# A change to a kernel

A Trainium2 kernel in raw Bass. Each change is traced through the code before it is run; then its result is given, and at the end why.

## The inputs

From the reference program:

~~~python
kernel_name = 'mk_decoder_preln_d2_seqx_r8_8986c2'
~~~

The reference program's inputs, by name, type and shape:

~~~text
x: float32 [4, 256, 256]
ctx_2048: float32 [4, 1601, 256]
L0_attn_Wq: float32 [2048, 256]
L0_attn_Wk: float32 [2048, 256]
L0_attn_Wv: float32 [2048, 256]
L0_attn_Wg: float32 [2048, 256]
L0_attn_Wo: float32 [256, 2048]
L0_attn_Ws1: float32 [16, 256]
L0_attn_Ws2: float32 [1024, 16]
L0_attn_bs2: float32 [1024]
L0_attn_g_norm_weight: float32 [128]
L0_xattn_q_w: float32 [256, 256]
L0_xattn_q_b: float32 [256]
L0_xattn_k_w: float32 [256, 256]
L0_xattn_k_b: float32 [256]
L0_xattn_v_w: float32 [256, 256]
L0_xattn_v_b: float32 [256]
L0_xattn_k_img_w: float32 [256, 256]
L0_xattn_k_img_b: float32 [256]
L0_xattn_v_img_w: float32 [256, 256]
L0_xattn_v_img_b: float32 [256]
L0_xattn_o_w: float32 [256, 256]
L0_xattn_o_b: float32 [256]
L0_xattn_norm_q_w: float32 [256]
L0_xattn_norm_k_w: float32 [256]
L0_xattn_norm_k_img_w: float32 [256]
L0_ffn_gate_w: float32 [256, 8]
L0_ffn_base_gate_up: float32 [256, 1024]
L0_ffn_base_down: float32 [512, 256]
L0_ffn_expert_gate_up: float32 [8, 256, 1024]
L0_ffn_expert_down: float32 [8, 512, 256]
L1_attn_W_attn: float32 [256, 768]
L1_attn_W_proj: float32 [256, 256]
L1_attn_lambda_q1: float32 [256]
L1_attn_lambda_k1: float32 [256]
L1_attn_lambda_q2: float32 [256]
L1_attn_lambda_k2: float32 [256]
L1_ffn_gate_w: float32 [704, 256]
L1_ffn_up_w: float32 [704, 256]
L1_ffn_down_w: float32 [256, 704]
L1_ffn_gate_s: float32 [704]
L1_ffn_up_s: float32 [704]
L1_ffn_down_s: float32 [256]
~~~

## The kernel

This version passes the check below. Parts that the changes do not touch are left out, as marked.

~~~python
from contextlib import ExitStack
import numpy as np
import concourse.bass as bass
from concourse import mybir
F32 = mybir.dt.float32
BF16 = mybir.dt.bfloat16
I32 = mybir.dt.int32
U32 = mybir.dt.uint32
ALU = mybir.AluOpType
ACT = mybir.ActivationFunctionType
AX = mybir.AxisListType
P = 128
B, T, D = 4, 256, 256
NT = B * T // P
DC = D // P
TB = T // P
HEADS = 16
CTX = 1601
IMG = 257
TXT = CTX - IMG
BANK = 512
# ... lines 22 to 27 left out
HD = D // HEADS
K_PARTS = (0, 1, 0, 2, 1, 0)
Q_PARTS = (0, 0, 1, 0, 1, 2)
STACK = HD * len(K_PARTS)
UNIT = HEADS // DC
GROUP = 4
VW = HD + 1
EXPERTS = 8
# ... lines 36 to 43 left out
def const_layout():
    at, n = {}, 0
    for name, w in (("ident", P), ("causal", 3 * P), ("ones", P), ("cos", T), ("sin", T),
                    ("aug", CTX), ("pen_q", 2 * 400), ("pen_k", 3 * T), ("after", 3 * T),
# ... lines 48 to 51 left out
def const_table():
# ... lines 53 to 67 left out
    aug = np.zeros((P, CTX), np.float32)
# ... lines 69 to 72 left out
    key = np.arange(CTX)
    q = np.arange(T)
    hidden = key[None, :] > q[:, None] + (CTX - T)
    pen = np.where(hidden, np.float32(FAR), np.float32(0.0))
    last = pen[:, CTX - 400:]
# ... lines 78 to 80 left out
    for j in range(3):
        k0 = (10 + j) * P
        k1 = min(k0 + P, CTX)
# ... lines 84 to 87 left out
    fl = np.full((T,), MASKED * np.sqrt(HD), np.float32)
# ... lines 89 to 91 left out
    r = np.arange(P) % HD
    put("lam", np.stack([(r < HD // 2) * 1.0, (r >= HD // 2) * -1.0], 1).astype(np.float32))
    return c
class Lane:
    def __init__(self, sem):
        self.sem, self.count, self.todo, self.seen = sem, 0, [], {}
    def wait(self, *after):
        for token in after:
            if token is None or token == ():
# ... lines 101 to 105 left out
            if self.seen.get(id(sem), 0) < n:
                self.seen[id(sem)] = n
                self.todo.append(lambda e, sem=sem, n=n: e.wait_ge(sem, n))
    def __call__(self, emit, *after):
        self.wait(*after)
        self.count += 1
        self.todo.append(lambda e: emit(e).then_inc(self.sem, 1))
        return (self.sem, self.count)
    def dma(self, out, in_, done, *after):
        self.wait(*after)
        done[1] += 16
        self.todo.append(lambda e: e.dma_start(out, in_).then_inc(done[0], 16))
        return (done[0], done[1])
# ... lines 119 to 121 left out
class Ring:
    def __init__(self, buffers):
        self.buffers, self.free, self.n = buffers, [()] * len(buffers), 0
        self.held = [False] * len(buffers)
    def ready(self):
        return not self.held[self.n % len(self.buffers)]
    def take(self):
        i = self.n % len(self.buffers)
        assert not self.held[i]
        self.held[i] = True
        self.n += 1
        return i, self.buffers[i], self.free[i]
    def give(self, i, *tokens):
        self.held[i] = False
        self.free[i] = list(tokens)
def build(nc, a, out, layers=6, start=0):
    whole = ExitStack()
    with whole:
        sem_n = [0]
        def sem(name):
            return whole.enter_context(nc.semaphore(name))
        pe, act, dve, pool, sp = (Lane(sem(f"{n}_done")) for n in ("pe", "act", "dve", "pool", "sp"))
        lanes = (pe, act, dve, pool, sp)
# ... lines 145 to 147 left out
        def dma_sem(name):
            s = [sem(name), 0]
            all_dma.append(s)
            return s
        def barrier():
# ... lines 153 to 155 left out
            for s in all_dma:
                free_sems.append(s)
            all_dma.clear()
        free_sems = []
        def load_sem(name):
            if free_sems:
                s = free_sems.pop()
                all_dma.append(s)
                return s
            return dma_sem(name)
        def alloc(ctx, name, shape, dt=F32):
            return ctx.enter_context(nc.sbuf_tensor(name, shape, dt))
        x = alloc(whole, "x", [P, NT, D])
        hT = alloc(whole, "hT", [P, DC, B * T])
# ... lines 170 to 177 left out
        x_in = sp.dma(x[:], a["x"].rearrange("(n p) d -> p n d", p=P), s_x)
# ... lines 179 to 231 left out
        def slot_attention(h_ready):
            with ExitStack() as ctx:
                def sb(name, shape, dt=F32):
                    return alloc(ctx, "gsa_" + name, shape, dt)
                HT = HEADS * DK
                G8 = 8
                wq, wk, wv, wg = (sb(n, [P, DC, HT]) for n in ("wq", "wk", "wv", "wg"))
                wo = sb("wo", [P, HEADS, D])
                ws1 = sb("ws1", [P, DC, RANK])
                ws2 = sb("ws2", [P, HEADS * SLOTS])
# ... lines 242 to 255 left out
                mx, ssum = sb("mx", [P, TB, G8]), Ring([sb(f"ssum{i}", [P, TB, HEADS]) for i in range(2)])
# ... lines 257 to 259 left out
                ss = Ring([sb("ss0", [P, TB, HEADS])])
                og = Ring([sb("og0", [P, TB, HT])])
                rr, rt, rv = sb("rr", [P, TB, HEADS]), sb("rt", [P, TB, HEADS]), sb("rv", [P, TB, HEADS])
                ogT = Ring([sb(f"ogT{i}", [P, HEADS, P]) for i in range(1)])
                loads = {}
                def load(lane, key, dst, src):
                    loads[key] = lane.dma(dst, src, load_sem(f"gsa_{key}"))
                load(sp, "ws1", ws1[:], a["Ws1T"].rearrange("(c p) n -> p c n", p=P))
# ... lines 268 to 271 left out
                loads["ws2"] = sp.dma(ws2[0:RANK + 1, :], a["Ws2T"], load_sem("gsa_ws2"), zero_ws2)
                load(sp, "wv", wv[:], a["WvT"].rearrange("(c p) n -> p c n", p=P))
                load(act, "wq", wq[:], a["WqT"].rearrange("(c p) n -> p c n", p=P))
                load(sp, "wk", wk[:], a["WkT"].rearrange("(c p) n -> p c n", p=P))
# ... lines 276 to 278 left out
                load(sp, "wg", wg[:], a["WgT"].rearrange("(c p) n -> p c n", p=P))
                load(sp, "wo", wo[:], a["WoT"].rearrange("(h p) n -> p h n", p=P))
# ... lines 281 to 289 left out
                def running_sums(b, g):
# ... lines 291 to 309 left out
                    for i in range(TB):
# ... lines 311 to 313 left out
                        cj, cb, cfree = clip.take()
                        c = dve(lambda e, ps=ps, cb=cb: e.tensor_scalar(cb[:], ps, CLAMP, -CLAMP, ALU.min, ALU.max), t, cfree)
                        front.give(j, c)
                        x_ = act(lambda e, cb=cb, i=i: e.activation(eb[:, i, :], cb[:], ACT.Exp), c, ef)
                        clip.give(cj, x_)
                        es_ready.append(x_)
                        yield
                    for i in range(TB):
# ... lines 322 to 329 left out
                        enz_ready.append(r)
                        yield
                    info.update(es=(ei, eb, es_ready), enz=(zi, zb, enz_ready))
                def slots_and_values(b, g):
# ... lines 334 to 338 left out
                    for hp in range(0, G8 // 2, 2):
# ... lines 340 to 346 left out
                        cj, cb, cfree = clip.take()
                        c = dve(lambda e, ps=ps, cb=cb: e.tensor_scalar(cb[:], ps, CLAMP, -CLAMP, ALU.min, ALU.max), t, cfree)
                        front.give(j, c)
                        x_ = act(lambda e, cb=cb, hp=hp: e.activation(
                            tb[:, hp:hp + 2, :], cb[:].rearrange("p (i t) -> p i t", i=2), ACT.Exp), c, tf)
                        clip.give(cj, x_)
                        esT_ready.append(x_)
                        yield
                    if g == HEADS // G8 - 1:
                        u.give(ui, t)
                    for i in range(TB):
                        for f in range(0, G8 * DK, BANK):
# ... lines 359 to 368 left out
                            v_ready.append(r)
                            yield
                    info.update(esT=(ti, tb, esT_ready), v=(vi, vb, v_ready))
                def scores(b, g):
# ... lines 373 to 377 left out
                    def project(h):
                        j, ps, free = front.take()
                        def mm(e, ps=ps):
                            for s, w in enumerate((wq, wk)):
# ... lines 382 to 422 left out
                    for k in range(G8 + 2):
                        if k < G8:
                            q[k] = project(g * G8 + k)
                        if 1 <= k <= G8:
                            s[k - 1] = score(g * G8 + k - 1, *q.pop(k - 1))
                        if k >= 2:
                            info["ok"] = slot(g * G8 + k - 2, *s.pop(k - 2))
# ... lines 430 to 451 left out
                def outputs(b, g):
# ... lines 453 to 461 left out
                    for hp in range(g * G8 // 2, (g + 1) * G8 // 2):
# ... lines 463 to 476 left out
                        for s in range(2):
# ... lines 478 to 486 left out
                            ws.append((wi, wb, r))
# ... lines 488 to 497 left out
                        k = act(lambda e, gp=gp, tb=tb: e.activation(tb[:], gp, ACT.Tanh, scale=0.5), t, tf)
# ... lines 499 to 530 left out
                    if g == HEADS // G8 - 1:
# ... lines 532 to 539 left out
                        for i in range(TB):
                            o4 = ogb[:, i, :].rearrange("p (h d) -> p h d", h=HEADS)
                            n = [dve(lambda e, i=i, o4=o4, h4=h4: e.tensor_tensor(
                                o4[:, h4:h4 + 4], o4[:, h4:h4 + 4], rr[:, i, h4:h4 + 4].unsqueeze(2).broadcast_to([P, 4, DK]), ALU.mult),
                                k, og_last) for h4 in range(0, HEADS, 4)]
# ... lines 545 to 547 left out
                            for h4 in range(0, HEADS, 4):
# ... lines 549 to 554 left out
                                cp.append(act(lambda e, ps=ps, ob=ob, h4=h4: e.copy(
# ... lines 556 to 558 left out
                            tail.append(t)
                            j, ps, free = back.take()
                            def mm(e, ps=ps, ob=ob):
                                for h in range(HEADS):
                                    m = e.matmul(ps[:, 0:D], ob[:, h, :], wo[:, h, :], start=(h == 0), stop=(h == HEADS - 1))
# ... lines 564 to 573 left out
                order = [(b, g) for b in range(B) for g in range(HEADS // G8)]
                softmaxed = set()
                LAG = 6
                def back_stream():
                    for n, unit in enumerate(order):
                        while unit not in softmaxed:
                            yield "held"
                        if n + 1 < len(order):
# ... lines 582 to 585 left out
                for _ in running_sums(*order[0]):
                    pass
                for n, unit in enumerate(order):
                    ahead = [slots_and_values(*unit)]
                    if n + 1 < len(order):
                        ahead.append(running_sums(*order[n + 1]))
                    while not (esT.ready() and v.ready() and sm.ready()):
                        next(behind)
                    for _ in scores(*unit):
                        if ahead and next(ahead[0], "end") == "end":
                            ahead.pop(0)
                        for _ in range(2):
                            next(behind, None)
                    for left in ahead:
                        for _ in left:
                            next(behind, None)
                    softmaxed.add(unit)
                for _ in behind:
                    pass
                barrier()
        def split(ps, p0, p1, p2, r, free, *after):
            k0 = act(lambda e: e.copy(p0, ps), free, *after)
            k1 = dve(lambda e: e.tensor_tensor(r, ps, p0, ALU.subtract), k0, free)
            k2 = dve(lambda e: e.tensor_copy(p1, r), k1, free)
            k3 = pool(lambda e: e.tensor_tensor(p2, r, p1, ALU.subtract), k2)
            return k1, k3
        def store_q(tag, parts, *after):
            dram = nc.dram_tensor(f"{tag}_q_parts", (3, D, B * T), BF16, kind="Internal").ap()
            done = load_sem(f"{tag}_qparts")
            for p in range(3):
# ... lines 616 to 638 stand in the diff
                self.rest = sb("rest", [P, TB, 2, UNIT])
                self.negf = sb("negf", [P, TB, 2, UNIT])
                self.neg = sb("neg", [P, TB, 2, 3, UNIT], BF16)
                self.negT = Ring([sb(f"negT{i}", [2 * 3 * UNIT, TB, P], BF16) for i in range(2)])
                self.e = Ring([sb(f"e{i}", [P, GROUP, T]) for i in range(3)])
                self.accs = Ring([sb(f"accs{i}", [P, BANK]) for i in range(2)])
                self.rec = sb("rec", [P, 2 * TB, GROUP])
                self.part_att = sb("part_att", [P, 2 * TB, GROUP, VW])
                self.att = Ring([sb(f"att{i}", [P, TB, D]) for i in range(2)])
                self.free_max = ()
                self.att_of, self.att_ready = {}, {}
                self.exp_banks = Ring([banks[0], banks[1]])
                self.acc_bank = Ring([bank[4]])
                self.work = Ring(bank[5:8])
                aug = sb("aug", [P, keys])
                lo = at["aug"][0]
                row = STACK if sets == 2 else STACK + 6
                aug_in = act.dma(aug[STACK:STACK + 3 * sets, :], a["consts"][row:row + 3 * sets, lo:lo + keys], load_sem(f"{tag}_aug"))
                aug_bf = sb("aug_bf", [P, keys], BF16)
                rows = slice(STACK, STACK + 3 * sets)
                aug_cast = dve(lambda e: e.tensor_copy(aug_bf[rows], aug[rows]), aug_in)
                self.kst_aug = [act.dma(t[rows], aug_bf[rows].unsqueeze(1).broadcast_to([3 * sets, UNIT, keys]),
                                        load_sem(f"{tag}_aug{i}"), aug_cast) for i, t in enumerate(self.kst.buffers)]
# ... lines 662 to 665 left out
                self.k_in_dram = {}
                self.v_of = {}
            def store_k(self, b, pi, parts, *after):
                for c in range(DC):
                    t = sp.dma(self.k_dram[b, c].rearrange("q p k -> p q k"), parts[:, :, c, :], self.pw_sem, *after)
                self.parts.give(pi, t)
                self.k_in_dram[b] = t
            def load_unit(self, b, c):
                ki, kb, kf = self.kst.take()
                qi, qb, qf = self.qst.take()
                for s, p in enumerate(K_PARTS):
                    k_in = sp.dma(kb[s * HD:(s + 1) * HD], self.k_dram[b, c, p].rearrange("(h r) k -> r h k", r=HD),
                                  self.k_sem[ki], self.k_in_dram[b], kf)
                for s, p in enumerate(Q_PARTS):
                    q_in = sp.dma(qb[s * HD:(s + 1) * HD],
                                  self.q_dram[p, c * P:(c + 1) * P, b * T:(b + 1) * T].rearrange("(h r) t -> r h t", r=HD),
                                  self.q_sem[qi], self.q_stored, qf)
                self.units[b, c] = dict(ki=ki, kb=kb, k_in=k_in, qi=qi, qb=qb, q_in=q_in)
            def maxima(self, b, c):
# ... lines 685 to 687 left out
                for h in range(UNIT):
                    for i in range(TB):
                        for n, (lo, hi) in enumerate(self.chunks):
                            j, ps, free = self.work.take()
                            pen = self.masked and hi == self.keys
# ... lines 693 to 701 left out
                            red.append(r)
                            yield
                pm, top = self.part_max, self.top
                nc_ = len(self.chunks)
                split_at = nc_ - 1 if self.sets == 2 else nc_
                k = [dve(lambda e: e.tensor_reduce(top[:, :, 0, :], pm[:, :, :, 0:split_at], AX.X, ALU.max), red, self.free_max)]
                if self.sets == 2:
                    k.append(dve(lambda e: e.tensor_copy(top[:, :, 1, :], pm[:, :, :, nc_ - 1]), red))
                if self.masked:
                    k = [dve(lambda e, i=i: e.tensor_scalar(top[:, i, 0, :], top[:, i, 0, :], self.floor[:, i:i + 1], None, ALU.max), k)
                         for i in range(TB)]
                S = self.sets
# ... lines 714 to 721 left out
                if self.masked:
                    u["em"] = self.em.take()
                    emi, emb, emf = u["em"]
                    k_ = act(lambda e: e.activation(emb[:], negf[:, :, 0, :], ACT.Exp, bias=self.masked_bias[:, 0:1], scale=self.scale), u["top_ready"], emf, self.bias_ready)
# ... lines 726 to 741 left out
                for s in range(3 * S):
                    n_in = sp.dma(qb[STACK + s:STACK + s + 1], nb[s * UNIT:(s + 1) * UNIT].rearrange("h i t -> h (i t)"),
# ... lines 744 to 747 left out
            def exps(self, b, c):
# ... lines 749 to 754 left out
                def sums(hg, n, ei, eb, ready):
# ... lines 756 to 758 left out
                    rows, use = self.tiles[n][1], self.tiles[n][2]
                    def mm(e, ps=ps, n=n, eb=eb, hg=hg):
                        for (r0, r1, s, first, last) in use:
                            for h in range(GROUP):
                                m = e.matmul(ps[32 * h:32 * h + VW, s * T:(s + 1) * T], vb[r0:r1, n, c * UNIT + hg * GROUP + h, :],
                                             eb[r0:r1, h, :], start=first, stop=last, skip_group_check=True)
# ... lines 765 to 767 left out
                    if n == self.nk - 1:
                        self.side.append(self.finish(b, c, hg, aj, ps, t))
                        self.step()
                for hg, n in work:
                    k0, rows, _ = self.tiles[n]
                    j, bb, free = self.exp_banks.take()
                    pen = self.masked and n >= 10
# ... lines 775 to 786 left out
                    x_ = act(lambda e, bb=bb, eb=eb, rows=rows: e.activation(
                        eb[0:rows].rearrange("p h t -> p (h t)"), bb[0:rows].rearrange("p a b -> p (a b)"), ACT.Exp, scale=self.scale), t, ef)
# ... lines 789 to 799 left out
            def finish(self, b, c, hg, aj, ps, t):
                S = self.sets
# ... lines 802 to 818 left out
                cols = slice(c * P + hg * GROUP * HD, c * P + (hg + 1) * GROUP * HD)
                dst = ab[:, :, cols].rearrange("p i (h w) -> p i h w", h=GROUP)
                rb = rec.unsqueeze(3).broadcast_to([P, S * TB, GROUP, HD])
                pa = self.part_att[:, 0:S * TB]
                if self.masked:
                    u = self.units[b, c]
                    heads = slice(c * UNIT + hg * GROUP, c * UNIT + (hg + 1) * GROUP)
                    cb = self.hid_of[b]
                    emb = u["em"][1][:, :, hg * GROUP:(hg + 1) * GROUP].unsqueeze(3).broadcast_to([P, TB, GROUP, VW])
                    k = pool(lambda e: e.tensor_tensor(pa, cb[1][:, :, heads, :], emb, ALU.mult), u["em_ready"], cb[2], self.pa_free)
                    k = dve(lambda e: e.tensor_tensor(pa, pa, f4[:, :, :, 0:VW], ALU.add), k, t)
                    self.work.give(j, k)
                    k = dve(lambda e: e.reciprocal(rec, pa[:, :, :, HD]), k)
                    k = dve(lambda e: e.tensor_tensor(dst, pa[:, :, :, 0:HD], rb, ALU.mult), k, af)
# ... lines 833 to 837 left out
                k = dve(lambda e: e.reciprocal(rec, f4[:, :, :, HD]), t, self.pa_free)
                if S == 1:
                    k = dve(lambda e: e.tensor_tensor(dst, f4[:, :, :, 0:HD], rb, ALU.mult), k, af)
                    self.work.give(j, k)
                    self.pa_free = k
                else:
                    k = dve(lambda e: e.tensor_tensor(pa[:, :, :, 0:HD], f4[:, :, :, 0:HD], rb, ALU.mult), k)
                    self.work.give(j, k)
                    k = pool(lambda e: e.tensor_tensor(dst, pa[:, 0:TB, :, 0:HD], pa[:, TB:2 * TB, :, 0:HD], ALU.add), k, af)
# ... lines 847 to 849 left out
            def step(self):
                for g in list(self.side):
                    if next(g, "end") == "end":
                        self.side.remove(g)
            def drive(self, prep, deliver, can_prep, early=None):
                order = [(b, c) for b in range(B) for c in range(DC)]
                def background():
                    for b, c in order[1:]:
# ... lines 858 to 860 left out
                        if c == DC - 1 and b + 1 < B:
# ... lines 862 to 878 left out
                for _ in range(self.lead):
                    next(bg)
                for _ in self.maxima(0, 0):
                    pass
                for n, (b, c) in enumerate(order):
                    if early and c == 0 and 0 < b < B - 1:
                        early(b + 1)
                    owed = 0.0
                    for _ in self.exps(b, c):
                        self.step()
                        owed += self.pace / 2
                        while owed >= 1:
                            owed -= 1
                            if next(bg, None) == "held":
                                owed = 0.0
                    while n + 1 < len(order) and order[n + 1] not in ready:
                        if next(bg, None) == "held":
                            self.step()
                    if c == DC - 1:
                        self.vaug.give(self.v_of[b][0], (pe.sem, pe.count))
                        self.side.append(deliver(b))
                while self.side:
                    self.step()
        def to_columns(A, ab, ai, ready, wo, wo_ready, b, bias=None):
# ... lines 903 to 905 left out
            for i in range(TB):
# ... lines 907 to 914 left out
                cps.append(cp)
# ... lines 916 to 918 left out
            for i in range(TB):
# ... lines 920 to 924 left out
                t = pe(mm, cps, wo_ready, free)
                n = b * TB + i
                k = x_ready[n]
                if bias is not None:
                    k = pool(lambda e, n=n: e.tensor_tensor(x[:, n, :], x[:, n, :], bias, ALU.add), k, wo_ready)
                x_ready[n] = dve(lambda e, ps=ps, n=n: e.tensor_tensor(x[:, n, :], x[:, n, :], ps[:, 0:D], ALU.add), t, k)
                A.work.give(j, x_ready[n])
                yield
            aT.give(ti, t)
        def cross_attention(h_ready):
            tiles = [(n * P, P, [(0, P, 0, n == 0, False)]) for n in range(TXT // P)]
            mixed = TXT - TXT // P * P
            tiles.append((TXT // P * P, mixed + 1, [(0, mixed, 0, False, True), (mixed, mixed + 1, 1, True, False)]))
            for n in range(2):
                tiles.append((TXT + 1 + n * P, P, [(0, P, 1, False, n == 1)]))
# ... lines 940 to 946 stand in the diff
                A.pace, A.delay, A.lead = 3.6, 16, 28
                wkv = [sb(f"wkv{s}", [P, DC, 2 * D]) for s in range(2)]
                wo = sb("wo", [P, DC, D])
                bo = sb("bo", [P, D])
                wq, bq, nq = sb("wq", [P, DC, D]), sb("bq", [P, D]), sb("nq", [P, D])
                bkv = [sb(f"bkv{s}", [P, 2 * D]) for s in range(2)]
                nk = [sb(f"nk{s}", [P, D]) for s in range(2)]
                sw, s_wq = load_sem("xa_w"), load_sem("xa_wq")
                act.dma(bq[:], a["xa_q_b"].partition_broadcast(P), s_wq)
                act.dma(nq[:], a["xa_norm_q_w"].partition_broadcast(P), s_wq)
                q_in = sp.dma(wq[:], a["xa_q_w"].rearrange("(c p) n -> p c n", p=P), s_wq)
                for s, t in enumerate(("", "_img")):
                    for i, kv in enumerate(("k", "v")):
                        sp.dma(wkv[s][:, :, i * D:(i + 1) * D], a[f"xa_{kv}{t}_w"].rearrange("(c p) n -> p c n", p=P), sw)
                        act.dma(bkv[s][:, i * D:(i + 1) * D], a[f"xa_{kv}{t}_b"].partition_broadcast(P), sw)
                    act.dma(nk[s][:], a[f"xa_norm_k{t}_w"].partition_broadcast(P), sw)
                act.dma(bo[:], a["xa_o_b"].partition_broadcast(P), sw)
                w_in = sp.dma(wo[:], a["xa_o_w"].rearrange("(c p) n -> p c n", p=P), sw)
                NKT = len(tiles)
                ctxT = Ring([sb("ctxT", [P, DC, CTX])])
                c_sem = [load_sem(f"xa_ctxT{i}") for i in range(1)]
# ... lines 968 to 970 left out
                r1 = Ring([sb(f"r1{i}", [P, DC, P]) for i in range(2)])
# ... lines 972 to 974 left out
                def fetch(b):
                    ci, cb, cf = ctxT.take()
                    c_of[b] = ci, cb, act.dma(cb[:], a["ctxT_split"][b].rearrange("(c p) k -> p c k", p=P), c_sem[ci], cf)
                def to_queries():
                    q, ks, kq = kk, [], ss_one
                    for n in range(NT):
# ... lines 981 to 989 left out
                        ks.append(kq)
# ... lines 991 to 996 left out
                    pi, pb, pf = A.parts.take()
                    done = []
                    for n in range(NT):
# ... lines 1000 to 1005 left out
                        ri, rb, rf = r1.take()
                        p3 = ps[:, 0:D].rearrange("p (c t) -> p c t", c=DC)
                        pp = [pb[:, i, :, n * P:(n + 1) * P] for i in range(3)]
                        kr, kd = split(p3, *pp, rb[:], rf, t)
                        A.work.give(j, kr)
                        r1.give(ri, kd)
                        done.append(kd)
                    state["kk_free"] = t
                    A.q_dram, A.q_stored = store_q("xa", pb, done)
                    A.parts.give(pi, A.q_stored)
                def prep(b):
                    ci, cb, c_in = c_of[b]
                    vi, vb, vf = A.vaug.take()
                    ks, vs = [], []
                    for n, (k0, rows, use) in enumerate(tiles):
                        j, ps, free = A.work.take()
                        def mm(e, ps=ps, k0=k0, use=use):
                            for (r0, r1_, s, _, _) in use:
                                for c in range(DC):
                                    m = e.matmul(ps[r0:r1_, :], cb[:, c, k0 + r0:k0 + r1_], wkv[s][:, c, :], start=(c == 0), stop=(c == DC - 1))
                            return m
                        t = pe(mm, c_in, w_in, free)
                        for (r0, r1_, s, _, _) in use:
                            k = dve(lambda e, ps=ps, n=n, r0=r0, r1_=r1_, s=s: e.tensor_tensor(
                                kk[r0:r1_, n, :], ps[r0:r1_, 0:D], bkv[s][r0:r1_, 0:D], ALU.add), t, state["kk_free"])
                            kv = dve(lambda e, ps=ps, n=n, r0=r0, r1_=r1_, s=s: e.tensor_tensor(
                                vb[r0:r1_, n, :, 0:HD], ps[r0:r1_, D:2 * D].rearrange("p (h w) -> p h w", h=HEADS),
                                bkv[s][r0:r1_, D:2 * D].rearrange("p (h w) -> p h w", h=HEADS), ALU.add), t, vf, A.v_ones[vi])
# ... lines 1034 to 1038 left out
                    ctxT.give(ci, t)
                    if b + 1 < B:
                        fetch(b + 1)
# ... lines 1042 to 1047 left out
                    pi, pb, pf = A.parts.take()
                    done = []
                    def scale(n):
                        for (r0, r1_, s, _, _) in tiles[n][2]:
# ... lines 1052 to 1054 left out
                    scaled = [scale(0), scale(1)]
                    for n, (k0, rows, use) in enumerate(tiles):
                        if n + 2 < len(tiles):
                            scaled.append(scale(n + 2))
# ... lines 1059 to 1065 left out
                        ri, rb, rf = r1.take()
                        p3 = ps[:, 0:D].rearrange("p (c t) -> p c t", c=DC)[:, :, 0:rows]
                        pp = [pb[:, i, :, k0:k0 + rows] for i in range(3)]
                        kr, kd = split(p3, *pp, rb[:, :, 0:rows], [rf, pf], t)
                        A.work.give(j, kr)
                        r1.give(ri, kd)
                        done.append(kd)
                        yield
                    state["kk_free"] = t
                    A.store_k(b, pi, pb, done)
                def deliver(b):
                    for _ in range(6):
                        yield
                    ai, ab, _ = A.att_of[b]
                    yield from to_columns(A, ab, ai, A.att_ready[b], wo, w_in, b, bo[:])
                    yield from normed_ahead(b, A.work)
                fetch(0)
                to_queries()
                A.drive(prep, deliver, lambda b: A.vaug.ready())
                barrier()
# ... lines 1086 to 1092 stand in the diff
                A.pace, A.delay, A.lead = 6.0, 6, 4
                w = sb("w", [P, DC, 3 * D])
                wp = sb("wp", [P, DC, D])
                lam_c = sb("lam_c", [P, 2])
                lq = sb("lq", [P, 4, D])
                lp = sb("lp", [P, D])
                dots = sb("dots", [P, 2])
                ex = sb("ex", [P, 2])
                lam = sb("lam", [P, 1])
                col = sb("col", [P, 1])
                s_l, s_w = load_sem("da_l"), load_sem("da_w")
                act.dma(lam_c[:], const("lam"), s_l)
                for i, n in enumerate(("q1", "k1", "q2", "k2")):
                    l_in = act.dma(lq[:, i, :], a[f"lambda_{n}"].partition_broadcast(P), s_l)
                sp.dma(wp[:], a["W_proj"].rearrange("(c p) n -> p c n", p=P), s_w)
                w_in = sp.dma(w[:], a["W_attn_heads"].rearrange("(c p) n -> p c n", p=P), s_w)
# ... lines 1109 to 1118 left out
                qp = sb("qp", [P, 3, DC, B * T], BF16)
                qf = Ring([sb(f"qf{i}", [P, BANK]) for i in range(2)])
                r1 = Ring([sb(f"r1{i}", [P, BANK]) for i in range(2)])
                done = []
                for c in range(DC):
                    for f in range(0, B * T, BANK):
# ... lines 1125 to 1133 left out
                        ri, rb, rf = r1.take()
                        pp = [qp[:, i, c, f:f + BANK] for i in range(3)]
                        kr, kd = split(qb[:], *pp, rb[:], rf, k)
                        qf.give(qi, kr)
                        r1.give(ri, kd)
                        done.append(kd)
                A.q_dram, A.q_stored = store_q("da", qp, done)
                def prep(b):
                    pi, pb, pf = A.parts.take()
                    done = []
                    for c in range(DC):
# ... lines 1145 to 1151 left out
                        ri, rb, rf = r1.take()
                        pp = [pb[:, i, c, :] for i in range(3)]
                        kr, kd = split(ps[:, 0:T], *pp, rb[:, 0:T], [rf, pf], t)
                        A.work.give(j, kr)
                        r1.give(ri, kd)
                        done.append(kd)
                        yield
                    A.store_k(b, pi, pb, done)
                    vi, vb, vf = A.vaug.take()
                    vs = []
                    for i in range(TB):
# ... lines 1163 to 1169 left out
                        k = dve(lambda e, ps=ps, i=i: e.tensor_copy(vb[:, i, :, 0:HD], ps[:, 0:D].rearrange("p (h w) -> p h w", h=HEADS)),
                                t, vf, A.v_ones[vi])
                        A.work.give(j, k)
                        vs.append(k)
                        yield
                    A.v_of[b] = (vi, vb, vs)
                def deliver(b):
                    for _ in range(6):
                        yield
                    ai, ab, _ = A.att_of[b]
                    yield from to_columns(A, ab, ai, A.att_ready[b], wp, wp_ready, b)
                    yield from normed_ahead(b, A.work)
                A.drive(prep, deliver, lambda b: A.vaug.ready())
                barrier()
        def context_attention(h_ready):
            full = CTX // P
            tiles = [(n * P, P, [(0, P, 0, n == 0, False)]) for n in range(full)]
# ... lines 1187 to 1193 stand in the diff
                A.pen_k = sb("pen_k", [P, 3, T], BF16)
                A.floor = sb("floor", [P, 2])
                A.masked_bias = sb("masked_bias", [P, 1])
                A.em = Ring([sb(f"em{i}", [P, TB, UNIT]) for i in range(2)])
                after = sb("after", [P, 3, T])
                hid = Ring([sb(f"hid{i}", [P, TB, HEADS, VW]) for i in range(2)])
# ... lines 1200 to 1207 stand in the diff
                act.dma(rb[:, 0:nq_], const("pen_q"), s_c)
                act.dma(rb[:, nq_:nq_ + nk_], const("pen_k"), s_c)
                act.dma(after[:], const("after").rearrange("p (n t) -> p n t", n=3), s_c)
                c_in = act.dma(A.floor[:], const("floor"), s_c)
                k1 = pool(lambda e: e.tensor_copy(A.pen_q[:].rearrange("p i k -> p (i k)"), rb[:, 0:nq_]), c_in)
# ... lines 1213 to 1219 stand in the diff
                    ri_, rb_, rf_ = r1.take()
                    pp = [pb[:, i, c, 0:B * T] for i in range(3)]
                    kr, kd = split(hT[:, c, :], *pp, rb_[:, 0:B * T], rf_, h_ready)
                    r1.give(ri_, kd)
                    done.append(kd)
                A.q_dram, A.q_stored = store_q("ca", pb, done)
# ... lines 1226 to 1246 stand in the diff
                    k2 = pool(lambda e: e.tensor_copy(vb[0:CTX - full * P, full, :, 0:HD],
                                                      wb[0:CTX - full * P, full, :].rearrange("p (h w) -> p h w", h=HEADS)), v_in)
                    cv.give(wi, k, k2)
                    A.v_of[b] = (vi, vb, [k, k2])
                def prep(b):
                    _, vb, (k, k2) = A.v_of[b]
                    hi_, hb, hf = hid.take()
                    ks = []
                    for i in range(TB):
                        j, ps, free = A.work.take()
                        def mm(e, ps=ps, i=i):
                            for n in range(3):
                                rows = tiles[10 + n][1]
                                m = e.matmul(ps[:, 0:W], after[0:rows, n, i * P:(i + 1) * P],
# ... lines 1261 to 1264 left out
                        A.work.give(j, k3)
                        ks.append(k3)
                        yield
                    A.hid_of[b] = (hi_, hb, ks)
                def deliver(b):
                    for _ in range(6):
                        yield
                    ai, ab, _ = A.att_of[b]
                    for i in range(TB):
                        n = b * TB + i
                        x_ready[n] = pool(lambda e, n=n, i=i: e.tensor_tensor(x[:, n, :], x[:, n, :], ab[:, i, :], ALU.add),
                                          x_ready[n], A.att_ready[b])
                    A.att.give(ai, x_ready[n])
                    hid.give(A.hid_of[b][0], A.att_ready[b])
# ... lines 1279 to 1284 stand in the diff
                    return alloc(ctx, "moe_" + name, shape, dt)
                IC = INTER0 // P
                wgate = sb("wgate", [P, DC, EXPERTS])
                iota = sb("iota", [P, EXPERTS])
                s_g = load_sem("moe_gate")
                act.dma(iota[:], const("experts"), s_g)
                g_in = act.dma(wgate[:], a["gate_w"].rearrange("(c p) n -> p c n", p=P), s_g)
                gu = Ring([sb(f"gu{i}", [P, DC, 2 * INTER0]) for i in range(3)])
                dn = Ring([sb(f"dn{i}", [P, IC, D]) for i in range(3)])
                w_sem = [load_sem(f"moe_w{i}") for i in range(3)]
                lg, pr = sb("lg", [P, NT, EXPERTS]), sb("pr", [P, NT, EXPERTS])
                lmx, lsum = sb("lmx", [P, NT]), sb("lsum", [P, NT])
                top, idx, idf = sb("top", [P, NT, 8]), sb("idx", [P, NT, 8], U32), sb("idf", [P, NT, 8])
                tsum = sb("tsum", [P, NT])
                comb = sb("comb", [P, NT, EXPERTS])
# ... lines 1300 to 1323 left out
                for n in range(NT):
                    k1 = dve(lambda e, n=n: e.max(top[:, n, :], pr[:, n, :]), k)
                    ks.append(dve(lambda e, n=n: e.max_index(idx[:, n, :], top[:, n, :], pr[:, n, :]), k1))
# ... lines 1327 to 1337 left out
                def fetch(x_):
                    gi, gb, gf = gu.take()
                    di, db, df = dn.take()
                    src_g = a["base_gate_up"] if x_ == EXPERTS else a["expert_gate_up"][x_]
                    src_d = a["base_down"] if x_ == EXPERTS else a["expert_down"][x_]
                    sp.dma(gb[:], src_g.rearrange("(c p) n -> p c n", p=P), w_sem[gi], gf, df)
                    w = sp.dma(db[:], src_d.rearrange("(c p) n -> p c n", p=P), w_sem[gi])
                    r = pool(lambda e, db=db: e.tensor_scalar(db[:], db[:], 0.5, None, ALU.mult), w)
                    weights[x_] = (gi, gb, di, db, w, r)
                def hidden(x_, half):
# ... lines 1348 to 1351 left out
                    for i in range(IC):
                        jj = []
                        for s in range(2):
# ... lines 1355 to 1360 left out
                            jj.append((j, ps, pe(mm, w, h_ready, free)))
                        ti, tb, tf = tg.take()
                        (j0, g_, tg_), (j1, u_, tu_) = jj
                        k = act(lambda e, g_=g_, tb=tb: e.activation(tb[:], g_, ACT.Tanh, scale=0.5), tg_, tf)
# ... lines 1365 to 1369 left out
                        ms.append(k)
# ... lines 1371 to 1376 left out
                            for s in range(2):
                                for i in range(IC):
                                    m = e.matmul(ps[:, s * D:(s + 1) * D], hb[:, i, (n2 + s) * P:(n2 + s + 1) * P], db[:, i, :],
                                                 start=(i == 0), stop=(i == IC - 1))
                            return m
                        t = pe(mm, ms, r, free)
                        for s in range(2):
                            n = half * (BANK // P) + n2 + s
                            sc = 1.0 if x_ == EXPERTS else comb[:, n, x_:x_ + 1]
                            x_ready[n] = dve(lambda e, ps=ps, s=s, n=n, sc=sc: e.scalar_tensor_tensor(
                                x[:, n, :], ps[:, s * D:(s + 1) * D], sc, x[:, n, :], ALU.mult, ALU.add), t, x_ready[n], comb_ready)
                        yring.give(j, x_ready[n])
                    hm.give(hi_, t)
                    return t
                order = [EXPERTS] + list(range(EXPERTS))
# ... lines 1392 to 1397 stand in the diff
                        if pend:
                            t = down(*pend)
# ... lines 1400 to 1405 stand in the diff
                down(*pend)
                barrier()
        def feed_forward(h_ready):
            with ExitStack() as ctx:
                def sb(name, shape, dt=F32):
                    return alloc(ctx, "ffn_" + name, shape, dt)
                wg, wu = sb("wg", [P, DC, INTER1]), sb("wu", [P, DC, INTER1])
                wd = sb("wd", [P, I1C, D])
                gs, us, gh, sc = (sb(n, [P, I1C]) for n in ("gs", "us", "gh", "sc"))
                ds = sb("ds", [P, D])
                s_w, s_s = load_sem("ffn_w"), load_sem("ffn_s")
                full = INTER1 // P
                tail = INTER1 - full * P
                act.dma(gs[:], a["gate_s"], s_s)
                act.dma(us[:], a["up_s"], s_s)
                s_in = act.dma(ds[:], a["down_s"].partition_broadcast(P), s_s)
                sp.dma(wg[:], a["ffn_gateT"].rearrange("(c p) n -> p c n", p=P), s_w)
                sp.dma(wu[:], a["ffn_upT"].rearrange("(c p) n -> p c n", p=P), s_w)
                sp.dma(wd[:, 0:full, :], a["ffn_downT"][0:full * P].rearrange("(c p) n -> p c n", p=P), s_w)
                w_in = sp.dma(wd[0:tail, full, :], a["ffn_downT"][full * P:INTER1], s_w)
# ... lines 1426 to 1430 left out
                for i in range(I1C):
                    k1 = pool(lambda e, i=i, r=size[i]: e.tensor_scalar(wd[0:r, i, :], wd[0:r, i, :], sc[0:r, i:i + 1], None, ALU.mult), gh_ready, w_in)
                    wr.append(pool(lambda e, i=i, r=size[i]: e.tensor_tensor(wd[0:r, i, :], wd[0:r, i, :], ds[0:r, :], ALU.mult), k1))
# ... lines 1434 to 1437 left out
                for half in range(2):
                    cols = slice(half * BANK, (half + 1) * BANK)
                    ms = []
                    for i in range(I1C):
                        r = size[i]
                        jj = []
                        for w in (wg, wu):
# ... lines 1445 to 1449 left out
                            jj.append((j, ps, pe(mm, w_in, h_ready, free)))
                        ti, tb, tf = tg.take()
                        (j0, g_, tg_), (j1, u_, tu_) = jj
                        k = act(lambda e, g_=g_, tb=tb, i=i, r=r: e.activation(tb[0:r], g_[0:r], ACT.Tanh, scale=gh[0:r, i:i + 1]), tg_, tf, gh_ready)
# ... lines 1454 to 1458 left out
                        ms.append(k)
# ... lines 1460 to 1472 left out
        for n, phase in list(enumerate(phases))[start:layers]:
            if n == start or phases[n - 1] is experts:
# ... lines 1475 to 1478 left out
        for n in range(0, NT, 2):
            stored = sp.dma(o_v[:, n:n + 2, :], x[:, n:n + 2, :], s_out, x_ready[n], x_ready[n + 1])
        sp.wait(stored)
        with nc.Block() as block:
            block.sync(sp.run)
# ... lines 1484 to 1491 left out
def arrays_of(i):
    f = {k: np.asarray(v) for k, v in i.items()}
    ctx = f["ctx_2048"]
    half = D // HEADS // 2
    W = f["L1_attn_W_attn"]
    C = D // 2
    q1, k1, q2, k2 = (W[:, n * C:(n + 1) * C].reshape(D, HEADS, half) for n in range(4))
    out = {
        "x": f["x"].reshape(B * T, D),
        "ctx": ctx,
        "ctxT": ctx.transpose(0, 2, 1),
        "ctxT_split": np.concatenate([ctx[:, IMG:], ctx[:, IMG - 1:IMG], ctx[:, :IMG - 1]], 1).transpose(0, 2, 1),
# ... lines 1504 to 1523 left out
def kernel(**inputs):
# ... lines 1525 to 1528 left out
    aps = {k: nc.dram_tensor(f"in_{k}", v.shape, mybir.dt.from_np(v.dtype), kind="ExternalInput").ap()
           for k, v in arrays.items()}
    out = nc.dram_tensor("out_x", (B * T, D), F32, kind="ExternalOutput").ap()
    build(nc, aps, out)
    r = run_bass_kernel_spmd(nc, [{f"in_{k}": v for k, v in arrays.items()}], core_ids=[0])
    return r.results[0]["out_x"].reshape(B, T, D)
~~~

## The check

Each version is built for the chip and then run in the instruction-level simulator with its race detector on. The run must end, and the outputs must be finite and agree with the reference within bounds. A version can fail by a data race, a semaphore race, a deadlock, NaN or inf, wrong values, a read of memory that it has not written, or a refusal by the build. The simulator fills memory that was never written with NaN and refuses most reads of bytes that still belong to an earlier tile.

## Change 1, to the kernel above

~~~diff
--- before.py
+++ after.py
@@ -616,23 +616,24 @@
                 stored = sp.dma(dram[p].rearrange("(c p) t -> p c t", p=P), parts[:, p, :, 0:B * T], done, *after)
             return dram, stored
         class Attention:
-            def __init__(self, ctx, tag, queries, keys, scale, tiles, chunks, sets, masked=False):
+            def __init__(self, ctx, tag, keys, scale, tiles, chunks, sets, masked=False, k_dram=None):
                 self.tag, self.keys, self.scale, self.tiles, self.chunks = tag, keys, scale, tiles, chunks
                 self.sets, self.masked = sets, masked
-                self.q_dram, self.q_stored = queries
                 def sb(name, shape, dt=F32):
                     return alloc(ctx, f"{tag}_{name}", shape, dt)
                 self.sb = sb
                 self.nk = len(tiles)
                 self.K = STACK + 3 * sets
-                self.k_dram = nc.dram_tensor(f"{tag}_k_parts", (B, DC, 3, P, keys), BF16, kind="Internal").ap()
+                self.k_dram = k_dram
+                if k_dram is None:
+                    self.k_dram = nc.dram_tensor(f"{tag}_k_parts", (B, DC, 3, P, keys), BF16, kind="Internal").ap()
                 self.kst = Ring([sb(f"kst{i}", [P, UNIT, keys], BF16) for i in range(2)])
                 self.qst = Ring([sb(f"qst{i}", [P, UNIT, T], BF16) for i in range(2)])
                 self.k_sem = [load_sem(f"{tag}_kst{i}") for i in range(2)]
                 self.q_sem = [load_sem(f"{tag}_qst{i}") for i in range(2)]
                 self.n_sem = [load_sem(f"{tag}_neg{i}") for i in range(2)]
                 self.vaug = Ring([sb(f"vaug{i}", [P, self.nk, HEADS, VW]) for i in range(2)])
-                self.parts = Ring([sb("parts0", [P, 3, DC, keys], BF16)])
+                self.parts = Ring([sb("parts", [P, 3, DC, B * T if k_dram is not None else keys], BF16)])
                 self.pw_sem = load_sem(f"{tag}_kparts")
                 self.part_max = sb("part_max", [P, TB, UNIT, len(chunks)])
                 self.top = sb("top", [P, TB, 2, UNIT])
@@ -940,7 +941,7 @@
             w = TXT // 3
             chunks = [(0, w), (w, 2 * w), (2 * w, TXT), (TXT, CTX)]
             with ExitStack() as ctx:
-                A = Attention(ctx, "xa", (None, None), CTX, HD ** -0.5, tiles, chunks, 2)
+                A = Attention(ctx, "xa", CTX, HD ** -0.5, tiles, chunks, 2)
                 A.pen_ready = None
                 sb = A.sb
                 A.attT = Ring([sb("attT", [P, DC, T])])
@@ -1086,7 +1087,7 @@
         def diff_attention(h_ready):
             tiles = [(n * P, P, [(0, P, 0, n == 0, n == TB - 1)]) for n in range(TB)]
             with ExitStack() as ctx:
-                A = Attention(ctx, "da", (None, None), T, (D // HEADS // 2) ** -0.5, tiles, [(0, T)], 1)
+                A = Attention(ctx, "da", T, (D // HEADS // 2) ** -0.5, tiles, [(0, T)], 1)
                 A.pen_ready = None
                 sb = A.sb
                 A.attT = Ring([sb("attT", [P, DC, T])])
@@ -1187,7 +1188,7 @@
             tiles.append((full * P, CTX - full * P, [(0, CTX - full * P, 0, False, True)]))
             chunks = [(0, 401), (401, 801), (801, 1201), (1201, CTX)]
             with ExitStack() as ctx:
-                A = Attention(ctx, "ca", (None, None), CTX, HD ** -0.5, tiles, chunks, 1, masked=True)
+                A = Attention(ctx, "ca", CTX, HD ** -0.5, tiles, chunks, 1, masked=True, k_dram=ctx_parts)
                 sb = A.sb
                 A.pace, A.delay, A.lead = 3.3, 16, 2
                 A.pen_q = sb("pen_q", [P, TB, 400], BF16)
@@ -1200,8 +1201,7 @@
                 A.hid_of = {}
                 A.bias_ready = dve(lambda e: e.memset(A.masked_bias[:], MASKED))
                 s_c = load_sem("ca_c")
-                ctxT = Ring([sb("ctxT", [P, DC, CTX])])
-                r1 = Ring([sb("r1", [P, CTX])])
+                r1 = Ring([sb(f"r1{i}", [P, CTX]) for i in range(2)])
                 cv = Ring([sb("cv", [P, full + 1, D])])
                 ri, rb, _ = r1.take()
                 nq_, nk_ = TB * 400, 3 * T
@@ -1213,7 +1213,7 @@
                 k2 = pool(lambda e: e.tensor_copy(A.pen_k[:].rearrange("p i k -> p (i k)"), rb[:, nq_:nq_ + nk_]), c_in)
                 A.pen_ready = [k1, k2]
                 r1.give(ri, k1, k2)
-                t_sem, v_sem = load_sem("ca_ctxT"), load_sem("ca_cv")
+                v_sem = load_sem("ca_cv")
                 pi, pb, _ = A.parts.take()
                 done = []
                 for c in range(DC):
@@ -1226,21 +1226,10 @@
                 A.parts.give(pi, A.q_stored)
                 W = HEADS * VW
                 def early(b):
-                    ci, cb, cf = ctxT.take()
-                    t_in = act.dma(cb[:], a["ctxT"][b].rearrange("(c p) k -> p c k", p=P), t_sem, cf)
+                    A.k_in_dram[b] = None
                     wi, wb, wf = cv.take()
                     act.dma(wb[:, 0:full, :], a["ctx"][b, 0:full * P, :].rearrange("(n p) d -> p n d", p=P), v_sem, wf)
                     v_in = act.dma(wb[0:CTX - full * P, full, :], a["ctx"][b, full * P:CTX, :], v_sem)
-                    pi, pb, pf = A.parts.take()
-                    done = []
-                    for c in range(DC):
-                        ri, rb, rf = r1.take()
-                        pp = [pb[:, i, c, :] for i in range(3)]
-                        kr, kd = split(cb[:, c, :], *pp, rb[:], [rf, pf], t_in)
-                        r1.give(ri, kd)
-                        done.append(kd)
-                    ctxT.give(ci, kr)
-                    A.store_k(b, pi, pb, done)
                     vi, vb, vf = A.vaug.take()
                     k = pool(lambda e: e.tensor_copy(vb[:, 0:full, :, 0:HD], wb[:, 0:full, :].rearrange("p n (h w) -> p n h w", h=HEADS)),
                              v_in, vf, A.v_ones[vi])
@@ -1279,6 +1268,32 @@
                     yield from normed_ahead(b, A.work)
                 A.drive(prep, deliver, lambda b: b in A.v_of and hid.ready(), early)
                 barrier()
+        ctx_parts = nc.dram_tensor("ca_k_parts", (B, DC, 3, P, CTX), BF16, kind="Internal").ap()
+        def context_parts(sb):
+            ctxT = Ring([sb(f"ctxT{i}", [P, CTX]) for i in range(2)])
+            r1 = Ring([sb("ctx_rest", [P, CTX])])
+            parts = Ring([sb(f"ctx_parts{i}", [P, 3, CTX], BF16) for i in range(2)])
+            in_sem = [load_sem(f"ctxT{i}") for i in range(2)]
+            out_sem = load_sem("ctx_parts")
+            loaded = []
+            order = [(b, c) for b in range(B) for c in range(DC)]
+            def fetch(b, c):
+                i, buf, free = ctxT.take()
+                loaded.append((i, buf, sp.dma(buf[:], a["ctxT"][b, c * P:(c + 1) * P, :], in_sem[i], free)))
+            fetch(*order[0])
+            yield
+            for n, (b, c) in enumerate(order):
+                if n + 1 < len(order):
+                    fetch(*order[n + 1])
+                i, buf, t_in = loaded.pop(0)
+                ri, rb, rf = r1.take()
+                pi, pb, pf = parts.take()
+                kr, kd = split(buf[:], *(pb[:, p, :] for p in range(3)), rb[:], [rf, pf], t_in)
+                ctxT.give(i, kr)
+                r1.give(ri, kd)
+                yield
+                parts.give(pi, sp.dma(ctx_parts[b, c].rearrange("q p k -> p q k"), pb[:], out_sem, kd))
+                yield
         def experts(h_ready):
             with ExitStack() as ctx:
                 def sb(name, shape, dt=F32):
@@ -1392,6 +1407,7 @@
                 for x_ in order[:2]:
                     fetch(x_)
                 pend = None
+                beside = context_parts(sb)
                 for n, x_ in enumerate(order):
                     for half in range(2):
                         hid = hidden(x_, half)
@@ -1400,6 +1416,7 @@
                             if half == 0:
                                 dn.give(weights[pend[0]][2], t)
                         pend = (x_, half, *hid)
+                        next(beside, None)
                     gu.give(weights[x_][0], hid[3])
                     if n + 2 < len(order):
                         fetch(order[n + 2])
~~~

### Trace

1. The hunks in order.
   - `Attention.__init__`: drops `queries`, adds `k_dram=None`, makes `parts` one buffer of width `B * T` (1024) for a caller that passes `k_dram`, else `keys`.
   - The xa, da and ca constructor calls follow the new signature; ca passes `k_dram=ctx_parts`.
   - ca drops its `ctxT` ring and `t_sem`, and `r1` becomes two buffers.
   - `early` loses the load, split and store of the K parts and sets `A.k_in_dram[b] = None`.
   - New `ctx_parts` DRAM tensor and generator `context_parts`: `ctxT` ring of 2, `r1` of 1, `parts` of 2, `in_sem` of 2, and one `out_sem`.
   - `experts` creates `beside` and advances it once per half.

2. Constructor. Is `q_dram` read before being set? xa, da and ca each assign `A.q_dram, A.q_stored = store_q(...)` before `A.drive`, and `load_unit` is its printed reader. xa's `parts` keeps width 1601 and its query slices end at 1024. da has keys 256, but its queries go into its own `qp` of width 1024. ca's `pb[:, i, c, 0:B * T]` exactly fills the width of 1024. The shapes close.

3. ca's `r1`. `rb` is used to column `nq_ + nk_` = 800 + 768 = 1568, within 1601. The query split uses 1024 columns. `r1.give(ri, k1, k2)` returns slot 0 with the two pool tokens; the splits for c = 0 and c = 1 take slots 1 and 0, and `rf_` is passed to `split`. Closed.

4. ca's space: `ctxT` of 2·1601·4 = 12808 bytes leaves, one more `r1` adds 6404, and `parts` falls from 19212 to 12288. ca shrinks. `experts` grows by 12808 + 6404 + 19212 = 38424 bytes per partition. INTER0 is in the left-out lines, so that total cannot be formed.

5. Removed waits. `load_unit` waited on `self.k_in_dram[b]`; it is now None, which `wait` tests for (`if token is None or token == ()`). What orders the stores before the K reads? `experts` ends in `barrier()`, and `out_sem`, obtained through `load_sem`, is in `all_dma` at that time. The barrier's waits stand in left-out lines, as does the `phases` list that must put `experts` before the context phase. No printed line contradicts either. The layout matches: `ctx_parts[b, c]` is (3, P, CTX), as `self.k_dram[b, c, p]` expects.

6. Does the generator finish? `order` in `experts` has 9 entries, two halves each: 18 calls of `next(beside, None)`. Call 1 issues fetch 0. Call 2 issues fetch 1 and split 0; call 3 store 0; call 4 fetch 2 and split 1; call 5 store 1; call 6 fetch 3 and split 2. Call 16 makes split 7, call 17 store 7, call 18 ends. All eight stores are issued before the barrier.

7. Input side. Fetch 2 takes `ctxT` slot 0 with `free` = kr of split 0, the DVE subtract that runs after the ACT copy; both readers are then finished. It uses `in_sem[0]`. Load 0 had completed before split 0 could run, so no other load is pending on that semaphore. The `ctxT` ring is sound.

8. The `r1` ring has one buffer. Split 1 waits on kd of split 0, the pool subtract that last reads it. In `split`, k0 and k1 wait on `[rf, pf]`, and k2 and k3 follow by token, so every write into a parts slot is behind `pf`. All operands are SBUF, legal for ACT, DVE and pool.

9. Can SP block for ever? Store n waits for kd n on pool, and pool also holds the `db` scaling that waits for weight loads. Those loads stand earlier on SP than any scaling emitted earlier on pool, so each token refers to an earlier emission. No cycle appears.

10. Output side. `parts.give(pi, sp.dma(ctx_parts[b, c]..., pb[:], out_sem, kd))` uses one semaphore for both slots. `dma` adds 16 to `done[1]`. Taking the base as 0 (a recycled semaphore only shifts all values): store 0 from slot 0 has token 16, store 1 from slot 1 has 32, store 2 has 48.
    Split 2 takes slot 0 with `pf` = 16, so ACT's k0 runs behind `wait_ge(out_sem, 16)`, and DVE also waits on that value.

11. Can store 1 increment `out_sem` before that wait is satisfied by store 0? Store 1 waits only on kd 1. Split 1 waits on its load, on kd 0 for `r1`, and on slot 1's empty free list; none is store 0's completion. Between the stores SP issues fetch 2, whose wait is kr 0, and possibly weight loads waiting on `gf, df`. No printed wait on SP names `out_sem`. Both stores may therefore be in flight when ACT stands at the wait.

12. Does being on one SP queue close it? The Trainium skill's DMA page says that completion is not FIFO per issuing engine, that a DMA's 16 comes from engines finishing separately, and that two DMAs in flight on one semaphore can satisfy a threshold early; it asks for one semaphore per in-flight slot. Thus 16 can consist of part of store 0 and part of store 1. Issue order gives nothing here.

13. Middle and last trips. Split 4 waits for 48 (store 2) with store 3 possibly pending; split 7 waits for 96 (store 5) with store 6 possibly pending. Each reuse from split 2 on repeats the ambiguity.

14. Is the same shape in the older stores? `store_k` puts two stores on `pw_sem`, but with one `parts` buffer, and the wait is for their sum, so nothing later is in flight. `w_sem`, `k_sem` and `q_sem` are kept per slot. The new `out_sem` differs from them.

15. Ranking: the ambiguous increment on `out_sem` comes first, at split 2's wait in the experts phase, and is structural on every schedule. Space in `experts` and the phase order remain unseen. The forecast is a semaphore race; the remaining way through is a checker that counts same-queue stores as ordered.

Verdict before the run: it fails with a semaphore race (chance of passing: 13 in 100).

### Result

The version failed with a semaphore race.

~~~text
SemaphoreRace: Activation (I-2190) waits for semaphore $110 gsa_wq >= 48, which can be met by SP (I-342) (incremented it to 48) and also by SP (I-350) (incremented it to 64): on hardware the wait may pass after either.
~~~

## Trying a fix

Steps 10 to 13 found it: `$110 gsa_wq` is likely the recycled `out_sem`. Activation's wait for 48 is `pf`; SP's I-342 (48) and I-350 (64) are likely stores 0 and 1, the base then being 32. Each `parts` slot needs its own semaphore.

~~~diff
--- before.py
+++ after.py
@@ -1275,5 +1275,5 @@
             parts = Ring([sb(f"ctx_parts{i}", [P, 3, CTX], BF16) for i in range(2)])
             in_sem = [load_sem(f"ctxT{i}") for i in range(2)]
-            out_sem = load_sem("ctx_parts")
+            out_sem = [load_sem(f"ctx_parts{i}") for i in range(2)]
             loaded = []
             order = [(b, c) for b in range(B) for c in range(DC)]
@@ -1293,5 +1293,5 @@
                 r1.give(ri, kd)
                 yield
-                parts.give(pi, sp.dma(ctx_parts[b, c].rearrange("q p k -> p q k"), pb[:], out_sem, kd))
+                parts.give(pi, sp.dma(ctx_parts[b, c].rearrange("q p k -> p q k"), pb[:], out_sem[pi], kd))
                 yield
         def experts(h_ready):
~~~

With `out_sem[pi]`, the next increment on a slot's semaphore is the store two splits later, which waits for `kd`, and that follows the Activation wait on `pf`. One more semaphore is taken, and `load_sem` enters it in `all_dma` for the barrier. Space is unchanged. The remaining risk is a fault hidden until now: the left-out barrier and phase order must place the stores before the context phase's K reads. That seems likely to hold. Chance of passing: 87 in 100.

The patched version passed the check.

The run confirms that one semaphore per `parts` slot clears the reported race and that no further fault stops the check; the patched version was not run on a chip. It cures the fault and gives up neither the two buffers nor the chance of two stores in flight. The base of 32 remains an inference from the message; the lines that would give it are left out. Making each store wait for the previous one would also mend it, at the cost of that overlap.

## Why change 1 failed

The Trainium skill's DMA page gives the rule: two DMAs in flight on one semaphore can fill a threshold early, so each in-flight slot needs its own. Before the change `store_k` was protected by its single `parts` buffer, whose next split waits for the sum of both stores.

Not run.

The trace in hindsight. The forecast was right, by the real cause. Steps 10 to 12 decided it, and they hold. The thresholds of steps 10 and 13 are counted from base 0, which step 10 states; if the message names stores 0 and 1, its values are shifted by a base of 32, which no printed line gives. Steps 4 and 5 leaned on left-out lines (INTER0, the barrier's body, `phases`); the patched version, which keeps the buffers and the phase order, settles those doubts for the check.

To carry over. When a change rotates DMAs over several buffers, check that each slot has its own completion semaphore, or that each increment a wait does not count is ordered after that wait or after the increments it counted; one SP queue does not order completions.
